# Sharing the last FFN group's residual tail between VectorE, ScalarE and GpSimd, with a reordered first attention step and a shorter PE warm-up

A Trainium2 kernel in raw Bass, reviewed for correctness before it was run.

## The reference

~~~python
import numpy as np
import jax
import jax.numpy as jnp
def _softmax(x, axis=-1):
    return jax.nn.softmax(x, axis=axis)
def _gelu(x):
    return jax.nn.gelu(x, approximate=True)
def _silu(x):
    return jax.nn.silu(x)
def _sigmoid(x):
    return jax.nn.sigmoid(x)
def _layernorm(x, axis=-1, eps=1e-05):
    m = jnp.mean(x, axis=axis, keepdims=True)
    v = jnp.var(x, axis=axis, keepdims=True)
    return (x - m) / jnp.sqrt(v + eps)
def _scatter_add(tgt, idx, src, axis=0):
    return tgt.at[idx].add(src)
def _segment_sum(src, seg, n):
    return jax.ops.segment_sum(src, seg, n)
kernel_name = 'mk_flamingo_gated_d1_seqx_r4_462b58'
def setup_inputs(seed: int=0):
    np.random.seed(seed)
    _w = jnp.asarray
    def _rec_inputs():
        import jax
        import jax.numpy as jnp
        _rk = jax.random.key(seed)
        x = 7.22e-05 + 1 * jax.random.normal(jax.random.fold_in(_rk, 1), (16, 128, 512), jnp.float32)
        _lenS = 128 - jax.random.randint(jax.random.fold_in(_rk, 7), (16,), 0, max(1, 128 // 4) + 1, jnp.int32)
        _lenS2 = 128 - jax.random.randint(jax.random.fold_in(_rk, 8), (16,), 0, max(1, 128 // 4) + 1, jnp.int32)
        _ctx_512P = jax.random.normal(jax.random.fold_in(_rk, 11), (16, 16, 128), jnp.float32)
        _ctx_512c = jax.random.dirichlet(jax.random.fold_in(_rk, 511), 0.3 * jnp.ones((16,), jnp.float32), (16, 128))
        _ctx_512t = jnp.einsum('bsk,bkd->bsd', _ctx_512c, _ctx_512P)
        _ctx_512t = _ctx_512t * jax.lax.rsqrt(jnp.mean(jnp.square(_ctx_512t)) + 1e-12) * 0.953939
        ctx_512 = -0.000514642 + 1.00011 * (_ctx_512t + 0.3 * jax.random.normal(jax.random.fold_in(_rk, 611), (16, 128, 128), jnp.float32))
        _g = jax.random.normal(jax.random.fold_in(_rk, 9001), (2, 1), jnp.float32)
        _g = jnp.sign(_g) * jnp.maximum(jnp.abs(_g), 1.0) + (_g == 0) * 1.0
        g_xattn = _g[0]
        g_ffn = _g[1]
        return (x, ctx_512, g_xattn, g_ffn)
    x, ctx_512, g_xattn, g_ffn = _rec_inputs()
    def _L0_xattn_setup():
        import jax, jax.numpy as jnp
        import numpy as np
        N_HEADS = 16
        N_KV_HEADS = 4
        ROPE_THETA = 10000.0
        EPS = 1e-05
        def _rms_norm(x, w):
            var = jnp.mean(x * x, axis=-1, keepdims=True)
            return x * jax.lax.rsqrt(var + EPS) * w
        def _rope_sin_cos(T, head_dim, dtype):
            inv_freq = 1.0 / ROPE_THETA ** (jnp.arange(0, head_dim, 2, dtype=jnp.float32) / head_dim)
            t = jnp.arange(T, dtype=jnp.float32)
            freqs = jnp.outer(t, inv_freq)
            emb = jnp.concatenate([freqs, freqs], -1)
            return (jnp.sin(emb).astype(dtype)[None, None], jnp.cos(emb).astype(dtype)[None, None])
        def _rotate_half(x):
            h = x.shape[-1] // 2
            x1, x2 = (x[..., :h], x[..., h:])
            return jnp.concatenate([-x2, x1], axis=-1)
        key = jax.random.key(seed)
        ks = jax.random.split(key, 6)
        B, T, C = (2, 512, 512)
        Ckv = C // N_HEADS * N_KV_HEADS
        return {'q': jax.random.normal(ks[0], (B, T, C), jnp.float32), 'k': jax.random.normal(ks[1], (B, T, Ckv), jnp.float32), 'v': jax.random.normal(ks[2], (B, T, Ckv), jnp.float32), 'q_norm_w': jnp.ones((C,), jnp.float32), 'k_norm_w': jnp.ones((Ckv,), jnp.float32), 'w_out': jax.random.normal(ks[3], (C, C), jnp.float32) * C ** (-0.5)}
    _L0_xattn_all = _L0_xattn_setup()
    _L0_xattn_in = {k: v for k, v in _L0_xattn_all.items() if k in ('q_norm_w', 'k_norm_w', 'w_out')}
    del _L0_xattn_all
    def _L0_ffn_setup():
        import jax, jax.numpy as jnp
        import numpy as np
        key = jax.random.key(seed)
        k1, k2, k3, k4, k5 = jax.random.split(key, 5)
        B, L, H, N = (2, 512, 512, 2048)
        x = jax.random.normal(k1, (B, L, H), dtype=jnp.float32)
        W0 = jax.random.normal(k2, (N, H), dtype=jnp.float32) * (1.0 / np.sqrt(H))
        bias0 = jax.random.normal(k3, (N,), dtype=jnp.float32) * 0.02
        W1 = jax.random.normal(k4, (H, N), dtype=jnp.float32) * (1.0 / np.sqrt(N))
        bias1 = jax.random.normal(k5, (H,), dtype=jnp.float32) * 0.02
        return {'x': x, 'W0': W0, 'bias0': bias0, 'W1': W1, 'bias1': bias1}
    _L0_ffn_all = _L0_ffn_setup()
    _L0_ffn_in = {k: v for k, v in _L0_ffn_all.items() if k in ('W0', 'bias0', 'W1', 'bias1')}
    del _L0_ffn_all
    return {'x': x, 'ctx_512': ctx_512, 'g_xattn': g_xattn, 'g_ffn': g_ffn, 'L0_xattn_q_norm_w': _L0_xattn_in['q_norm_w'], 'L0_xattn_k_norm_w': _L0_xattn_in['k_norm_w'], 'L0_xattn_w_out': _L0_xattn_in['w_out'], 'L0_ffn_W0': _L0_ffn_in['W0'], 'L0_ffn_bias0': _L0_ffn_in['bias0'], 'L0_ffn_W1': _L0_ffn_in['W1'], 'L0_ffn_bias1': _L0_ffn_in['bias1']}
def reference(x, ctx_512, g_xattn, g_ffn, L0_xattn_q_norm_w, L0_xattn_k_norm_w, L0_xattn_w_out, L0_ffn_W0, L0_ffn_bias0, L0_ffn_W1, L0_ffn_bias1):
    import jax
    import jax.numpy as jnp
    def _L0_xattn_ref(q, k, v, q_norm_w, k_norm_w, w_out):
        import jax, jax.numpy as jnp
        import numpy as np
        N_HEADS = 16
        N_KV_HEADS = 4
        ROPE_THETA = 10000.0
        EPS = 1e-05
        def _rms_norm(x, w):
            var = jnp.mean(x * x, axis=-1, keepdims=True)
            return x * jax.lax.rsqrt(var + EPS) * w
        def _rope_sin_cos(T, head_dim, dtype):
            inv_freq = 1.0 / ROPE_THETA ** (jnp.arange(0, head_dim, 2, dtype=jnp.float32) / head_dim)
            t = jnp.arange(T, dtype=jnp.float32)
            freqs = jnp.outer(t, inv_freq)
            emb = jnp.concatenate([freqs, freqs], -1)
            return (jnp.sin(emb).astype(dtype)[None, None], jnp.cos(emb).astype(dtype)[None, None])
        def _rotate_half(x):
            h = x.shape[-1] // 2
            x1, x2 = (x[..., :h], x[..., h:])
            return jnp.concatenate([-x2, x1], axis=-1)
        B, T, C = q.shape
        hd = C // N_HEADS
        g = N_HEADS // N_KV_HEADS
        q = _rms_norm(q, q_norm_w)
        k = _rms_norm(k, k_norm_w)
        q = q.reshape(B, T, N_HEADS, hd).transpose(0, 2, 1, 3)
        k = k.reshape(B, T, N_KV_HEADS, hd).transpose(0, 2, 1, 3)
        v = v.reshape(B, T, N_KV_HEADS, hd).transpose(0, 2, 1, 3)
        sin, cos = _rope_sin_cos(T, hd, q.dtype)
        q = q * cos + _rotate_half(q) * sin
        k = k * cos + _rotate_half(k) * sin
        qg = q.reshape(B, N_KV_HEADS, g, T, hd)
        scale = 1.0 / jnp.sqrt(jnp.asarray(hd, q.dtype))
        scores = jnp.einsum('bgnqd,bgkd->bgnqk', qg, k) * scale
        causal = jnp.tril(jnp.ones((T, T), bool))
        scores = jnp.where(causal, scores, jnp.asarray(-1e+30, scores.dtype))
        attn = jax.nn.softmax(scores, axis=-1)
        out = jnp.einsum('bgnqk,bgkd->bgnqd', attn, v)
        out = out.reshape(B, N_HEADS, T, hd).transpose(0, 2, 1, 3).reshape(B, T, C)
        return out @ w_out.T
    def _L0_ffn_ref(x, W0, bias0, W1, bias1):
        import jax, jax.numpy as jnp
        import numpy as np
        B, L, H = x.shape
        X = x.reshape(-1, H).astype(jnp.float16)
        D = jnp.dot(X.astype(jnp.float32), W0.T) + bias0
        D = jax.nn.gelu(D, approximate=False).astype(jnp.float16)
        E = jnp.dot(D.astype(jnp.float32), W1.T) + bias1
        return E.astype(jnp.float16).reshape(B, L, H)
    x = x + jnp.tanh(g_xattn[0]) * _L0_xattn_ref(_layernorm(x, axis=-1), ctx_512, ctx_512, L0_xattn_q_norm_w, L0_xattn_k_norm_w, L0_xattn_w_out)
    x = x + jnp.tanh(g_ffn[0]) * _L0_ffn_ref(_layernorm(x, axis=-1), L0_ffn_W0, L0_ffn_bias0, L0_ffn_W1, L0_ffn_bias1)
    return x
_drawn_inputs = setup_inputs
def setup_inputs(seed=0):
    import zlib
    import numpy as np
    out = dict(_drawn_inputs(seed))
    spreads = {'L0_xattn_q_norm_w': (1.0, 0.2), 'L0_xattn_k_norm_w': (1.0, 0.2)}
    factors = {'L0_ffn_bias0': 5.697, 'L0_ffn_bias1': 4.069}
    for name, (base, spread) in spreads.items():
        noise = np.random.default_rng([zlib.crc32(name.encode()), seed]).standard_normal(out[name].shape)
        drawn = base * np.exp(spread * noise) if base else spread * noise
        out[name] = jnp.asarray(drawn.astype(out[name].dtype))
    for name, factor in factors.items():
        out[name] = (out[name] * factor).astype(out[name].dtype)
    return out
~~~

## The kernel before

This version passed the check below.

~~~python
from contextlib import ExitStack
import numpy as np
import concourse.bass as bass
from concourse import mybir
P = 128
SEQS = 16
D = 512
HEADS = 16
GROUPS = 4
PER_GROUP = HEADS // GROUPS
HD = D // HEADS
KV = GROUPS * HD
QK = D + KV
HALF = HD // 2
F = 2048
KC = D // P
FC = F // P
TILES = 4
TOKENS = TILES * P
FFN_GROUPS = SEQS // TILES
EPS = 1e-5
THETA = 10000.0
MASKED = -1e30
W0_PART = 1024
W0_PARTS = KC * F // W0_PART
W1_PART = 2
WARM_UP = 6
W1_PARTS = FC // W1_PART
FP32 = mybir.dt.float32
FP32R = mybir.dt.float32r
FP16 = mybir.dt.float16
ALU = mybir.AluOpType
ACT = mybir.ActivationFunctionType
def build(nc, x, ctx, g_xattn, g_ffn, q_norm_w, k_norm_w, w_out_t, w0_t, bias0_in, w1_t, bias1_in, cos, sin, out):
    stack = ExitStack()
    with stack:
        def sem(name):
            return stack.enter_context(nc.semaphore(name))
        def sb(name, shape, dt=FP32, where=stack):
            return where.enter_context(nc.sbuf_tensor(name, shape, dt))
        x_all = sb("x_all", [P, SEQS, D])
        w0_hi = sb("w0_hi", [P, KC * F], FP32R)
        w0_lo = sb("w0_lo", [P, KC * F], FP32R)
        w0_raw = sb("w0_raw", [P, W0_PART])
        w1_raw = sb("w1_raw", [P, 2, W1_PART * D])
        x2_sums = sb("x2_sums", [P, SEQS, 6])
        gates = sb("gates", [P, 2])
        tanh_gates = sb("tanh_gates", [P, 2])
        minus_half = sb("minus_half", [P, SEQS])
        ident16 = sb("ident16", [P, P], FP16)
        bias0 = sb("bias0", [P, FC])
        bias1 = sb("bias1", [P, D])
        x2_moments = sb("x2_moments", [P, SEQS, 2])
        x2_radicand = sb("x2_radicand", [P, SEQS])
        x2_rnorm = sb("x2_rnorm", [P, SEQS])
        x_normed = sb("x_normed", [P, TILES, D], FP16)
        x_t = sb("x_t", [P, KC, TOKENS], FP32R)
        banks = [stack.enter_context(nc.psum_tensor(f"bank{i}", [P, D], FP32)) for i in range(8)]
        x_banks = [bank[:, :].bitcast(FP16).rearrange("p (a t) -> p a t", a=2) for bank in banks[:2]]
        ps_hidden = banks[2:4]
        x_landed = [sem(f"x_landed{u}") for u in range(2)]
        w0_landed = sem("w0_landed")
        w0_hi_done = sem("w0_hi_done")
        w0_split = sem("w0_split")
        w1_landed = [sem(f"w1_landed{u}") for u in range(2)]
        bias_landed = sem("bias_landed")
        x2_aggregated = sem("x2_aggregated")
        x2_radicand_made = sem("x2_radicand_made")
        x2_rnorm_made = sem("x2_rnorm_made")
        x_normed_made = sem("x_normed_made")
        x_transposed = sem("x_transposed")
        x_copied = sem("x_copied")
        hidden_summed = sem("hidden_summed")
        hidden_rounded = sem("hidden_rounded")
        def x2_statistics(dve, first, end):
            for b in range(first, end):
                last = nc.vector.bn_aggr(x2_moments[:, b, :], x2_sums[:, b, :])
            last.then_inc(x2_aggregated, 1)
            dve.wait_ge(x2_aggregated, 2 if first else 1)
            nc.vector.tensor_scalar(x2_radicand[:, first:end], x2_moments[:, first:end, 1], EPS, None, ALU.add)\
                .then_inc(x2_radicand_made, 1)
        def x2_inverse_root(pool, first, end):
            pool.wait_ge(x2_radicand_made, 2 if first else 1)
            nc.gpsimd.tensor_tensor(x2_rnorm[:, first:end], x2_radicand[:, first:end], minus_half[:, first:end],
                                    ALU.pow).then_inc(x2_rnorm_made, 1)
        def normalise_x2(dve, group):
            after(dve, x_transposed, 2 * group)
            for t in range(TILES):
                nc.vector.tensor_scalar(x_normed[:, t, :], tile(x_all, group, t), tile(x2_moments, group, t)[:, 0:1],
                                        column(x2_rnorm, group, t), ALU.subtract, ALU.mult).then_inc(x_normed_made, 1)
        def transpose_x(pe, group):
            after(pe, x_copied, 2 * group)
            pe.wait_ge(x_normed_made, TILES * group + TILES)
            for k in range(KC):
                for t in range(TILES):
                    last = nc.tensor.transpose(x_banks[k // 2][:, k % 2, t * P:(t + 1) * P],
                                               x_normed[:, t, k * P:(k + 1) * P], ident16[:, :])
                if k % 2:
                    last.then_inc(x_transposed, 1)
        def copy_x_t_dve(dve, group):
            dve.wait_ge(x_transposed, 2 * group + 1)
            after(dve, hidden_summed, FC * group)
            nc.vector.tensor_copy(x_t[:, 0:2, :], x_banks[0]).then_inc(x_copied, 1)
        def copy_x_t_act(act, group):
            act.wait_ge(x_transposed, 2 * group + 2)
            after(act, hidden_summed, FC * group)
            nc.scalar.activation(x_t[:, 2:4, :], x_banks[1], ACT.Copy).then_inc(x_copied, 1)
        def first_product(pe, group, f):
            after(pe, hidden_rounded, group * FC + f - 1)
            if isinstance(group, int) and group == 0 and f in (0, FC // 2):
                pe.wait_ge(w0_split, W0_PARTS if f else W0_PARTS - 1)
            for k in range(KC):
                for half in (w0_hi, w0_lo):
                    last = nc.tensor.matmul(ps_hidden[f % 2][:, :], half[:, k * F + f * P:k * F + (f + 1) * P],
                                            x_t[:, k, :], start=(k == 0 and half is w0_hi),
                                            stop=(k == KC - 1 and half is w0_lo))
            last.then_inc(hidden_summed, 1)
        attention(nc, sem, banks, x, ctx, g_xattn, g_ffn, q_norm_w, k_norm_w, w_out_t, w0_t, w1_t, cos, sin,
                  x_all, w0_hi, w0_lo, w0_raw, w1_raw, x2_sums, gates, tanh_gates, minus_half, ident16,
                  x_landed, w0_landed, w0_hi_done, w0_split, w1_landed, bias0_in, bias1_in, bias0, bias1, bias_landed,
                  x2_statistics, x2_inverse_root, normalise_x2, transpose_x, copy_x_t_dve, copy_x_t_act, first_product,
                  x2_rnorm_made, x_copied)
        feed_forward(nc, sem, banks, w1_t, out, x_all, w0_hi, w0_lo, w1_raw, tanh_gates, bias0, bias1, x_t, w1_landed,
                     bias_landed, x2_rnorm_made, x_copied, hidden_summed, hidden_rounded, x2_sums,
                     x2_statistics, x2_inverse_root, normalise_x2, transpose_x, copy_x_t_dve, copy_x_t_act,
                     first_product)
def after(eng, semaphore, value):
    if not (isinstance(value, int) and value <= 0):
        eng.wait_ge(semaphore, value)
def tile(tensor, group, t):
    if isinstance(group, int):
        return tensor[:, group * TILES + t, :]
    return tensor[:, bass.ds(group * TILES + t, 1), :].rearrange("p a c -> p (a c)")
def column(tensor, group, t):
    if isinstance(group, int):
        return tensor[:, group * TILES + t:group * TILES + t + 1]
    return tensor[:, bass.ds(group * TILES + t, 1)]
def attention(nc, sem, banks, x, ctx, g_xattn, g_ffn, q_norm_w, k_norm_w, w_out_t, w0_t, w1_t, cos_in, sin_in,
              x_all, w0_hi, w0_lo, w0_raw, w1_raw, x2_sums, gates, tanh_gates, minus_half, ident16,
              x_landed, w0_landed, w0_hi_done, w0_split, w1_landed, bias0_in, bias1_in, bias0, bias1, bias_landed,
              x2_statistics, x2_inverse_root, normalise_x2, transpose_x, copy_x_t_dve, copy_x_t_act, first_product,
              x2_rnorm_made, x_copied):
    stack = ExitStack()
    with stack:
        def sb(name, shape, dt=FP32):
            return stack.enter_context(nc.sbuf_tensor(name, shape, dt))
        cos = sb("cos", [P, HD])
        sin = sb("sin", [P, HD])
        norm_w = sb("norm_w", [P, QK])
        rope_cos = sb("rope_cos", [P, QK])
        rope_sin = sb("rope_sin", [P, QK])
        causal = sb("causal", [P, P])
        ident = sb("ident", [P, P])
        w_out = sb("w_out", [P, PER_GROUP, D])
        ctx_all = sb("ctx_all", [P, SEQS, KV])
        x_sums = sb("x_sums", [P, 2, 6])
        k_sums = sb("k_sums", [P, 2, 6])
        x_moments = sb("x_moments", [P, 2, 2])
        k_moments = sb("k_moments", [P, 2, 2])
        k_square = sb("k_square", [P, 2, 1])
        radicand = sb("radicand", [P, 2, 2])
        rnorm = sb("rnorm", [P, 2, 2])
        qk_normed = sb("qk_normed", [P, 2, QK])
        qk_cos = sb("qk_cos", [P, QK])
        qk_sin = sb("qk_sin", [P, QK])
        qk_roped = sb("qk_roped", [P, 2, QK])
        v_tile = sb("v_tile", [P, 2, KV])
        q_t = sb("q_t", [P, 2, D])
        k_diag = sb("k_diag", [P, 2, GROUPS * P])
        probs = sb("probs", [P, 2, HEADS * P])
        minus_max = sb("minus_max", [P, 2, HEADS])
        prob_sum = sb("prob_sum", [P, 2, HEADS])
        inv_sum = sb("inv_sum", [P, 2, HEADS])
        inv_wide = sb("inv_wide", [P, D])
        probs_t = sb("probs_t", [P, PER_GROUP, GROUPS * P])
        inv_sum_t = sb("inv_sum_t", [P, D])
        mixed_t = sb("mixed_t", [P, D])
        wait_slots = sb("wait_slots", [P, 1 + PER_GROUP])
        ones = sb("ones", [P, D])
        ps_scores = banks[:PER_GROUP]
        ps_mixed, ps_proj = banks[6:]
        probs_t_banks = banks[4:6] + ps_scores[2:]
        const_landed = sem("const_landed")
        gates_landed = sem("gates_landed")
        w_out_landed = sem("w_out_landed")
        const_zeroed = sem("const_zeroed")
        const_made = sem("const_made")
        cos_made = sem("cos_made")
        rope_made = sem("rope_made")
        gates_made = sem("gates_made")
        summed = sem("summed")
        aggregated = sem("aggregated")
        squared = sem("squared")
        radicand_made = sem("radicand_made")
        rnorm_made = sem("rnorm_made")
        normed = sem("normed")
        rope_products = sem("rope_products")
        roped = sem("roped")
        v_staged = sem("v_staged")
        qk_transposed = sem("qk_transposed")
        q_copied = sem("q_copied")
        k_copied = sem("k_copied")
        scored = sem("scored")
        masked = sem("masked")
        exped = sem("exped")
        inverted = sem("inverted")
        inv_widened = sem("inv_widened")
        k_zeroed = sem("k_zeroed")
        probs_transposed = sem("probs_transposed")
        probs_copied = [sem(f"probs_copied{u}") for u in range(2)]
        inv_transposed = sem("inv_transposed")
        inv_copied = sem("inv_copied")
        values_applied = sem("values_applied")
        divided = sem("divided")
        projected = sem("projected")
        residual_added = sem("residual_added")
        x2_summed = sem("x2_summed")
        class At:
            def __init__(self, b, half, u):
                self.b, self.half, self.u = b, half, u
        def at(b):
            return At(b, b // 2, b % 2) if 0 <= b < SEQS else None
        def seq(tensor, b):
            return tensor[:, b, :] if isinstance(b, int) else tensor[:, bass.ds(b, 1), :].rearrange("p a c -> p (a c)")
        def steps(eng, step):
            for b in range(2):
                step(lambda k: at(b + k))
            with eng.Fori(1, SEQS // 2 - 1) as i:
                for u in range(2):
                    step(lambda k: At(2 * i + u + k, i + (u + k) // 2, (u + k) % 2))
            for b in range(SEQS - 2, SEQS + 1):
                step(lambda k: at(b + k))
        block = stack.enter_context(nc.Block())
        @block.sync
        def _(sp):
            def load(c):
                after(sp, x_landed[c.u], 32 * c.half)
                sp.dma_start(seq(x_all, c.b), x_of(c.b)).then_inc(x_landed[c.u], 16)
                sp.dma_start(seq(ctx_all, c.b), ctx_of(c.b)).then_inc(x_landed[c.u], 16)
            def x_of(b):
                return x[b, :, :] if isinstance(b, int) else x[bass.ds(b, 1), :, :].rearrange("a p c -> (a p) c")
            def ctx_of(b):
                return ctx[b, :, :] if isinstance(b, int) else ctx[bass.ds(b, 1), :, :].rearrange("a p c -> (a p) c")
            load(at(0))
            sp.dma_start(norm_w[:, 0:D], q_norm_w.partition_broadcast(P)).then_inc(const_landed, 16)
            load(at(1))
            sp.dma_start(w_out[:, :, :].rearrange("p n c -> p (n c)"), w_out_t).then_inc(w_out_landed, 16)
            with sp.Fori(1, SEQS // 2) as i:
                load(At(2 * i, i, 0))
                load(At(2 * i + 1, i, 1))
            sp.dma_start(bias0[:, :], bias0_in).then_inc(bias_landed, 16)
            sp.dma_start(bias1[:, :], bias1_in.partition_broadcast(P)).then_inc(bias_landed, 16)
            per_row = F // W0_PART
            for n in range(W0_PARTS):
                after(sp, w0_split, n)
                k, h = n // per_row, n % per_row
                sp.dma_start(w0_raw[:, :], w0_t[k * P:(k + 1) * P, h * W0_PART:(h + 1) * W0_PART])\
                    .then_inc(w0_landed, 16)
            for n in range(2):
                load_w1(sp, w1_t, w1_raw, w1_landed, n)
        @block.gpsimd
        def _(pool):
            nc.gpsimd.memset(ident[:, :], 0.0).then_inc(const_zeroed, 1)
            nc.gpsimd.memset(ident16[:, :], 0.0).then_inc(const_zeroed, 1)
            nc.gpsimd.memset(causal[:, :], 0.0).then_inc(const_zeroed, 1)
            nc.gpsimd.memset(minus_half[:, :], -0.5).then_inc(const_made, 1)
            nc.gpsimd.memset(ones[:, :], 1.0).then_inc(const_made, 1)
            nc.gpsimd.memset(k_diag[:, :, :], 0.0).then_inc(k_zeroed, 1)
            pool.wait_ge(const_zeroed, 3)
            for m in (ident, ident16):
                nc.gpsimd.affine_select(out=m[:, :], in_=m[:, :], compare_op=ALU.not_equal, fill=1.0, base=0,
                                        pattern=[[-1, P]], channel_multiplier=1).then_inc(const_made, 1)
            nc.gpsimd.affine_select(out=causal[:, :], in_=causal[:, :], compare_op=ALU.is_ge, fill=MASKED, base=0,
                                    pattern=[[-1, P]], channel_multiplier=1).then_inc(const_made, 1)
            pool.wait_ge(const_made, 5)
            def inverse_roots(c):
                pool.wait_ge(radicand_made, 2 * c.b + 2)
                nc.gpsimd.tensor_tensor(rnorm[:, c.u, :], radicand[:, c.u, :], minus_half[:, 0:2], ALU.pow)\
                    .then_inc(rnorm_made, 1)
                pool.wait_ge(normed, 2 * c.b + 2)
            def rope_sines(c, halves_made):
                halves = qk_normed[:, c.u, :].rearrange("p (h s d) -> p h s d", s=2, d=HALF)
                table = rope_sin[:, :].rearrange("p (h s d) -> p h s d", s=2, d=HALF)
                turned = qk_sin[:, :].rearrange("p (h s d) -> p h s d", s=2, d=HALF)
                for s in halves_made:
                    nc.gpsimd.tensor_tensor(turned[:, :, s, :], halves[:, :, 1 - s, :], table[:, :, s, :], ALU.mult)\
                        .then_inc(rope_products, 1)
            def prepare(c):
                inverse_roots(c)
                pool.wait_ge(roped, c.b)
                nc.gpsimd.tensor_tensor(qk_cos[:, :], qk_normed[:, c.u, :], rope_cos[:, :], ALU.mult)\
                    .then_inc(rope_products, 1)
                rope_sines(c, (0, 1))
                pool.wait_ge(rope_products, 3 * c.b + 3)
                after(pool, qk_transposed, 2 * c.b - 2)
                nc.gpsimd.tensor_tensor(qk_roped[:, c.u, :], qk_cos[:, :], qk_sin[:, :], ALU.add).then_inc(roped, 1)
            def stage_values(c):
                after(pool, values_applied, c.b - 1)
                nc.gpsimd.tensor_copy(v_tile[:, c.u, :], seq(ctx_all, c.b)).then_inc(v_staged, 1)
            def widen(c):
                pool.wait_ge(inverted, c.b + 1)
                after(pool, inv_transposed, c.b)
                nc.gpsimd.tensor_tensor(inv_wide[:, :].rearrange("p (h d) -> p h d", d=HD),
                                        inv_sum[:, c.u, :].unsqueeze(2).to_broadcast([P, HEADS, HD]),
                                        ones[:, :].rearrange("p (h d) -> p h d", d=HD), ALU.mult)\
                    .then_inc(inv_widened, 1)
            def step(s):
                back, nxt = s(-1), s(1)
                if back:
                    widen(back)
                if nxt:
                    prepare(nxt)
                    stage_values(nxt)
                if not nxt and s(0):
                    x2_inverse_root(pool, 0, TILES)
            inverse_roots(at(0))
            pool.wait_ge(rope_made, 3)
            rope_sines(at(0), (1,))
            stage_values(at(0))
            steps(pool, step)
        @block.scalar
        def _(act):
            act.dma_start(cos[:, :], cos_in).then_inc(const_landed, 16)
            act.dma_start(sin[:, :], sin_in).then_inc(const_landed, 16)
            act.dma_start(norm_w[:, D:QK], k_norm_w.partition_broadcast(P)).then_inc(const_landed, 16)
            act.dma_start(gates[:, 0:1], g_xattn.partition_broadcast(P)).then_inc(gates_landed, 16)
            act.dma_start(gates[:, 1:2], g_ffn.partition_broadcast(P)).then_inc(gates_landed, 16)
            act.wait_ge(gates_landed, 32)
            nc.scalar.activation(tanh_gates[:, :], gates[:, :], ACT.Tanh).then_inc(gates_made, 1)
            def copy_probs_t(c, n):
                act.wait_ge(probs_transposed, PER_GROUP * c.b + n + 1)
                after(act, values_applied, c.b)
                nc.scalar.activation(probs_t[:, n, :], probs_t_banks[n][:, :], ACT.Copy).then_inc(probs_copied[0], 1)
            def exponentials(c, heads):
                for h in heads:
                    act.wait_ge(masked, HEADS * c.b + h + 1)
                    row = probs[:, c.u, h * P:(h + 1) * P]
                    nc.scalar.activation(row, row, ACT.Exp, bias=minus_max[:, c.u, h:h + 1], scale=-1.0,
                                         accum_out=prob_sum[:, c.u, h:h + 1]).then_inc(exped, 1)
            def step(s):
                front, back = s(0), s(-1)
                if front:
                    c = front
                    act.wait_ge(qk_transposed, 2 * c.b + 1)
                    nc.scalar.activation(q_t[:, c.u, :], ps_mixed[:, :], ACT.Copy).then_inc(q_copied, 1)
                    if back:
                        act.wait_ge(qk_transposed, 2 * c.b + 2)
                        for g in range(GROUPS):
                            rows = slice(g * HD, (g + 1) * HD)
                            nc.scalar.activation(k_diag[rows, c.u, g * P:(g + 1) * P], ps_scores[0][rows, 0:P],
                                                 ACT.Copy).then_inc(k_copied, 1)
                if back:
                    copy_probs_t(back, 0)
                    copy_probs_t(back, 2)
                if front:
                    exponentials(front, range(PER_GROUP))
                if back:
                    act.wait_ge(inv_transposed, back.b + 1)
                    after(act, divided, back.b)
                    nc.scalar.activation(inv_sum_t[:, :], ps_proj[:, :], ACT.Copy).then_inc(inv_copied, 1)
                if front:
                    exponentials(front, range(PER_GROUP, HEADS))
                else:
                    copy_x_t_act(act, 0)
            act.wait_ge(k_zeroed, 1)
            steps(act, step)
            nc.scalar.activation(wait_slots[:, 0:1], tanh_gates[:, 0:1], ACT.Gelu)
        @block.vector
        def _(dve):
            def carry_waits(slot):
                nc.vector.memset(wait_slots[:, slot:slot + 1], 0.0)
            def moments(c):
                dve.wait_ge(x_landed[c.u], 32 * c.half + 32)
                nc.vector.bn_stats(x_sums[:, c.u, :], seq(x_all, c.b)).then_inc(summed, 1)
                nc.vector.bn_stats(k_sums[:, c.u, :], seq(ctx_all, c.b)).then_inc(summed, 1)
                dve.wait_ge(summed, 2 * c.b + 2)
                carry_waits(PER_GROUP)
                nc.vector.bn_aggr(x_moments[:, c.u, :], x_sums[:, c.u, :]).then_inc(aggregated, 1)
                nc.vector.bn_aggr(k_moments[:, c.u, :], k_sums[:, c.u, :]).then_inc(aggregated, 1)
                dve.wait_ge(aggregated, 2 * c.b + 2)
                mean, var = k_moments[:, c.u, 0:1], k_moments[:, c.u, 1:2]
                nc.vector.scalar_tensor_tensor(k_square[:, c.u, :], mean, mean, var, ALU.mult, ALU.add)\
                    .then_inc(squared, 1)
                nc.vector.tensor_scalar(radicand[:, c.u, 0:1], x_moments[:, c.u, 1:2], HD * (1 + EPS), HD * EPS * EPS,
                                        ALU.mult, ALU.add).then_inc(radicand_made, 1)
                dve.wait_ge(squared, c.b + 1)
                nc.vector.tensor_scalar(radicand[:, c.u, 1:2], k_square[:, c.u, :], EPS, None, ALU.add)\
                    .then_inc(radicand_made, 1)
            def normalise(c):
                dve.wait_ge(rnorm_made, c.b + 1)
                after(dve, roped, c.b - 1)
                nc.vector.tensor_scalar(qk_normed[:, c.u, 0:D].rearrange("p (n g d) -> p g n d", g=GROUPS, d=HD),
                                        seq(x_all, c.b).rearrange("p (g n d) -> p g n d", g=GROUPS, d=HD), x_moments[:, c.u, 0:1],
                                        rnorm[:, c.u, 0:1], ALU.subtract, ALU.mult).then_inc(normed, 1)
                nc.vector.tensor_scalar(qk_normed[:, c.u, D:QK], seq(ctx_all, c.b), rnorm[:, c.u, 1:2], None,
                                        ALU.mult).then_inc(normed, 1)
            def mask_and_max(c, heads):
                if 0 in heads:
                    after(dve, probs_transposed, PER_GROUP * c.b - PER_GROUP)
                for n in heads:
                    dve.wait_ge(scored, PER_GROUP * c.b + n + 1)
                    carry_waits(n)
                    for g in range(GROUPS):
                        h = n * GROUPS + g
                        nc.vector.tensor_tensor_reduce(
                            out=probs[:, c.u, h * P:(h + 1) * P], in0=ps_scores[n][:, g * P:(g + 1) * P],
                            in1=causal[:, :], scale=-1.0, scalar=3.0e38, op0=ALU.add, op1=ALU.min,
                            accum_out=minus_max[:, c.u, h:h + 1]).then_inc(masked, 1)
            def copy_probs_t(c, n):
                dve.wait_ge(probs_transposed, PER_GROUP * c.b + n + 1)
                after(dve, values_applied, c.b)
                nc.vector.tensor_copy(probs_t[:, n, :], probs_t_banks[n][:, :]).then_inc(probs_copied[1], 1)
            def split_w0(n):
                if isinstance(n, int):
                    hi, lo = (t[:, n * W0_PART:(n + 1) * W0_PART] for t in (w0_hi, w0_lo))
                else:
                    hi, lo = (t[:, bass.ds(n * W0_PART, W0_PART)] for t in (w0_hi, w0_lo))
                dve.wait_ge(w0_landed, 16 * n + 16)
                nc.vector.tensor_copy(hi, w0_raw[:, :]).then_inc(w0_hi_done, 1)
                dve.wait_ge(w0_hi_done, n + 1)
                nc.vector.tensor_tensor(lo, w0_raw[:, :], hi.bitcast(FP32), ALU.subtract).then_inc(w0_split, 1)
            def sum_x2(c):
                dve.wait_ge(residual_added, c.b + 1)
                nc.vector.bn_stats(seq(x2_sums, c.b), seq(x_all, c.b)).then_inc(x2_summed, 1)
            def step(s):
                front, back, nxt = s(0), s(-1), s(1)
                if back:
                    dve.wait_ge(exped, HEADS * back.b + HEADS)
                    after(dve, inv_widened, back.b - 1)
                    nc.vector.reciprocal(inv_sum[:, back.u, :], prob_sum[:, back.u, :]).then_inc(inverted, 1)
                    copy_probs_t(back, 1)
                    copy_probs_t(back, 3)
                if front and back:
                    mask_and_max(front, (0,))
                if nxt:
                    normalise(nxt)
                if front and not back:
                    mask_and_max(front, (0,))
                if not front:
                    sum_x2(s(-2))
                if front:
                    mask_and_max(front, (1,))
                if back:
                    dve.wait_ge(values_applied, back.b + 1)
                    dve.wait_ge(inv_copied, back.b + 1)
                    nc.vector.tensor_tensor(mixed_t[:, :], ps_mixed[:, :], inv_sum_t[:, :], ALU.mult)\
                        .then_inc(divided, 1)
                if front:
                    mask_and_max(front, (2, 3))
                    if s(-2):
                        sum_x2(s(-2))
                if s(2):
                    moments(s(2))
                if front and front.u and s(-2) and nxt:
                    split_w0(front.half - 1)
                if nxt and not s(2):
                    split_w0(W0_PARTS - 2)
                if nxt and not s(2):
                    x2_statistics(dve, 0, TILES)
                if front and not nxt:
                    dve.wait_ge(x2_rnorm_made, 1)
                    normalise_x2(dve, 0)
                if not front:
                    copy_x_t_dve(dve, 0)
                    split_w0(W0_PARTS - 1)
                if back:
                    dve.wait_ge(projected, back.b + 1)
                    nc.vector.scalar_tensor_tensor(seq(x_all, back.b), ps_proj[:, :], tanh_gates[:, 0:1],
                                                   seq(x_all, back.b), ALU.mult, ALU.add).then_inc(residual_added, 1)
            moments(at(0))
            dve.wait_ge(const_landed, 64)
            w3 = norm_w[:, :].rearrange("p (h s d) -> p h s d", s=2, d=HALF)
            s3 = sin[:, :].rearrange("p (s d) -> p s d", s=2).unsqueeze(1)
            rs = rope_sin[:, :].rearrange("p (h s d) -> p h s d", s=2, d=HALF)
            n = QK // HD
            nc.vector.tensor_tensor(rope_cos[:, :].rearrange("p (h e) -> p h e", e=HD),
                                    norm_w[:, :].rearrange("p (h e) -> p h e", e=HD),
                                    cos[:, :].unsqueeze(1).to_broadcast([P, n, HD]), ALU.mult).then_inc(rope_made, 1)
            for s in range(2):
                nc.vector.tensor_tensor(rs[:, :, s, :], w3[:, :, 1 - s, :],
                                        s3[:, :, s, :].to_broadcast([P, n, HALF]), ALU.mult).then_inc(rope_made, 1)
            normalise(at(0))
            dve.wait_ge(normed, 2)
            dve.wait_ge(rope_made, 3)
            nc.vector.tensor_tensor(qk_cos[:, :], qk_normed[:, 0, :], rope_cos[:, :], ALU.mult).then_inc(rope_products, 1)
            nc.vector.tensor_tensor(qk_sin[:, :].rearrange("p (h s d) -> p h s d", s=2, d=HALF)[:, :, 0, :],
                                    qk_normed[:, 0, :].rearrange("p (h s d) -> p h s d", s=2, d=HALF)[:, :, 1, :],
                                    rs[:, :, 0, :], ALU.mult).then_inc(rope_products, 1)
            dve.wait_ge(rope_products, 3)
            nc.vector.tensor_tensor(qk_roped[:, 0, :], qk_cos[:, :], qk_sin[:, :], ALU.add).then_inc(roped, 1)
            dve.wait_ge(k_zeroed, 1)
            dve.wait_ge(qk_transposed, 2)
            for g in range(GROUPS):
                rows = slice(g * HD, (g + 1) * HD)
                nc.vector.tensor_copy(k_diag[rows, 0, g * P:(g + 1) * P], ps_scores[0][rows, 0:P]).then_inc(k_copied, 1)
            moments(at(1))
            dve.wait_ge(const_made, 5)
            dve.wait_ge(gates_made, 1)
            steps(dve, step)
        @block.tensor
        def _(pe):
            def transpose_qk(c):
                pe.wait_ge(roped, c.b + 1)
                after(pe, divided, c.b - 1)
                for n in range(PER_GROUP):
                    last = nc.tensor.transpose(ps_mixed[:, n * P:(n + 1) * P], qk_roped[:, c.u, n * P:(n + 1) * P], ident[:, :])
                last.then_inc(qk_transposed, 1)
                after(pe, masked, HEADS * c.b)
                nc.tensor.transpose(ps_scores[0][:, 0:P], qk_roped[:, c.u, D:QK], ident[:, :])\
                    .then_inc(qk_transposed, 1)
            def scores(c, heads):
                if 0 in heads:
                    pe.wait_ge(q_copied, c.b + 1)
                    pe.wait_ge(k_copied, GROUPS * (c.b + 1))
                for n in heads:
                    nc.tensor.matmul(ps_scores[n][:, :], q_t[:, c.u, n * P:(n + 1) * P], k_diag[:, c.u, :],
                                     start=True, stop=True).then_inc(scored, 1)
            def transpose_probs(c):
                for n in range(PER_GROUP):
                    pe.wait_ge(exped, HEADS * c.b + GROUPS * (n + 1))
                    if n < 2:
                        after(pe, probs_copied[n], 2 * c.b)
                    for g in range(GROUPS):
                        h = n * GROUPS + g
                        last = nc.tensor.transpose(probs_t_banks[n][:, g * P:(g + 1) * P],
                                                   probs[:, c.u, h * P:(h + 1) * P], ident[:, :])
                    last.then_inc(probs_transposed, 1)
            def transpose_inv_sum(c):
                pe.wait_ge(inv_widened, c.b + 1)
                after(pe, residual_added, c.b)
                for n in range(PER_GROUP):
                    last = nc.tensor.transpose(ps_proj[:, n * P:(n + 1) * P], inv_wide[:, n * P:(n + 1) * P], ident[:, :])
                last.then_inc(inv_transposed, 1)
            def apply_values(c, front):
                pe.wait_ge(v_staged, c.b + 1)
                for u in range(2):
                    pe.wait_ge(probs_copied[u], 2 * c.b + 2)
                if front:
                    pe.wait_ge(q_copied, front.b + 1)
                by_group = probs_t[:, :, :].rearrange("p n (g q) -> p g n q", g=GROUPS)
                for g in range(GROUPS):
                    rows = slice(g * HD, (g + 1) * HD)
                    last = nc.tensor.matmul(ps_mixed[rows, :], v_tile[:, c.u, rows], by_group[:, g, :, :],
                                            start=True, stop=True)
                last.then_inc(values_applied, 1)
            def project(c):
                pe.wait_ge(divided, c.b + 1)
                for n in range(PER_GROUP):
                    last = nc.tensor.matmul(ps_proj[:, :], mixed_t[:, n * P:(n + 1) * P], w_out[:, n, :],
                                            start=(n == 0), stop=(n == PER_GROUP - 1))
                last.then_inc(projected, 1)
            def step(s):
                front, back = s(0), s(-1)
                if front:
                    transpose_qk(front)
                if back:
                    transpose_probs(back)
                if front:
                    scores(front, (0, 1))
                else:
                    transpose_x(pe, 0)
                if back:
                    transpose_inv_sum(back)
                    apply_values(back, front)
                if front:
                    scores(front, (2, 3))
                if back:
                    project(back)
            pe.wait_ge(k_zeroed, 1)
            for _ in range(WARM_UP):
                nc.tensor.matmul(ps_proj[:, :], k_diag[:, 0, 0:P], k_diag[:, 1, :], start=True, stop=True)
            pe.wait_ge(const_made, 5)
            pe.wait_ge(w_out_landed, 16)
            steps(pe, step)
            pe.wait_ge(x_copied, 2)
            first_product(pe, 0, 0)
def load_w1(sp, w1_t, w1_raw, w1_landed, n):
    view = w1_t.rearrange("(m a p) c -> m p a c", a=W1_PART, p=P)
    sp.dma_start(w1_raw[:, n % 2, :].rearrange("p (a c) -> p a c", a=W1_PART), view[n, :, :, :])\
        .then_inc(w1_landed[n % 2], 16)
def feed_forward(nc, sem, banks, w1_t, out, x_all, w0_hi, w0_lo, w1_raw, tanh_gates, bias0, bias1, x_t, w1_landed,
                 bias_landed, x2_rnorm_made, x_copied, hidden_summed, hidden_rounded, x2_sums,
                 x2_statistics, x2_inverse_root, normalise_x2, transpose_x, copy_x_t_dve, copy_x_t_act, first_product):
    stack = ExitStack()
    with stack:
        def sb(name, shape, dt=FP32):
            return stack.enter_context(nc.sbuf_tensor(name, shape, dt))
        w1_hi = sb("w1_hi", [P, FC * D], FP32R)
        w1_lo = sb("w1_lo", [P, FC * D], FP32R)
        hidden16 = sb("hidden16", [P, 2, TOKENS], FP16)
        hidden = [sb(f"hidden{i}", [P, TOKENS], FP32R) for i in range(3)]
        ffn16 = sb("ffn16", [P, TILES, D], FP16)
        ps_hidden, ps_out = banks[2:4], banks[4:]
        hidden_ready = sem("hidden_ready")
        hidden_used = sem("hidden_used")
        w1_hi_done = sem("w1_hi_done")
        last_summed = sem("last_summed")
        w1_split = sem("w1_split")
        tile_summed = sem("tile_summed")
        ffn_rounded = sem("ffn_rounded")
        out_ready = sem("out_ready")
        stored = sem("stored")
        block = stack.enter_context(nc.Block())
        @block.sync
        def _(sp):
            for n in range(2, W1_PARTS):
                sp.wait_ge(w1_split, n - 1)
                load_w1(sp, w1_t, w1_raw, w1_landed, n)
            with sp.Fori(0, FFN_GROUPS) as group:
                for t in range(TILES):
                    sp.wait_ge(out_ready, group * TILES + t + 1)
                    sp.dma_start(out[bass.ds(group * TILES + t, 1), :, :].rearrange("a p c -> (a p) c"),
                                 tile(x_all, group, t)).then_inc(stored, 16)
            sp.wait_ge(stored, 16 * SEQS)
        @block.gpsimd
        def _(pool):
            x2_inverse_root(pool, TILES, SEQS)
        @block.scalar
        def _(act):
            def activate(group, f):
                step = group * FC + f
                act.wait_ge(hidden_summed, step + 1)
                nc.scalar.activation(hidden16[:, f % 2, :], ps_hidden[f % 2][:, :], ACT.Gelu,
                                     bias=bias0[:, f:f + 1]).then_inc(hidden_rounded, 1)
                act.wait_ge(hidden_rounded, step + 1)
                if f >= 3:
                    act.wait_ge(hidden_used, (FC - 1) * group + f - 2)
                else:
                    after(act, tile_summed, TILES * group)
                nc.scalar.activation(hidden[f % 3][:, :], hidden16[:, f % 2, :], ACT.Copy).then_inc(hidden_ready, 1)
            act.wait_ge(bias_landed, 32)
            for f in range(FC):
                activate(0, f)
            with act.Fori(1, FFN_GROUPS) as group:
                copy_x_t_act(act, group)
                for f in range(FC):
                    activate(group, f)
        @block.vector
        def _(dve):
            def split_w1(n):
                part = slice(n * W1_PART * D, (n + 1) * W1_PART * D)
                dve.wait_ge(w1_landed[n % 2], 16 * (n // 2) + 16)
                nc.vector.tensor_copy(w1_hi[:, part], w1_raw[:, n % 2, :]).then_inc(w1_hi_done, 1)
                dve.wait_ge(w1_hi_done, n + 1)
                nc.vector.tensor_tensor(w1_lo[:, part], w1_raw[:, n % 2, :], w1_hi[:, part].bitcast(FP32),
                                        ALU.subtract).then_inc(w1_split, 1)
            def round_tile(group, t):
                dve.wait_ge(tile_summed, TILES * group + t + 1)
                nc.vector.tensor_tensor(ffn16[:, t, :], ps_out[t][:, :], bias1[:, :], ALU.add).then_inc(ffn_rounded, 1)
            def add_residual(group, t):
                dve.wait_ge(ffn_rounded, TILES * group + t + 1)
                row = tile(x_all, group, t)
                nc.vector.scalar_tensor_tensor(row, ffn16[:, t, :], tanh_gates[:, 1:2], row, ALU.mult, ALU.add)\
                    .then_inc(out_ready, 1)
            def finish(group):
                for t in range(TILES):
                    round_tile(group, t)
                for t in range(TILES):
                    add_residual(group, t)
                dve.wait_ge(out_ready, TILES * group + TILES)
            def last_finish(group):
                for t in range(TILES):
                    round_tile(group, t)
                    add_residual(group, t)
            split_w1(0)
            nc.vector.bn_stats(x2_sums[:, SEQS - 1, :], x_all[:, SEQS - 1, :]).then_inc(last_summed, 1)
            split_w1(1)
            dve.wait_ge(last_summed, 1)
            x2_statistics(dve, TILES, SEQS)
            for n in range(2, W1_PARTS):
                split_w1(n)
            dve.wait_ge(x2_rnorm_made, 2)
            dve.wait_ge(bias_landed, 32)
            with dve.Fori(0, FFN_GROUPS - 1) as group:
                normalise_x2(dve, group + 1)
                copy_x_t_dve(dve, group + 1)
                finish(group)
            last_finish(FFN_GROUPS - 1)
        @block.tensor
        def _(pe):
            def second_product(group, f, t, last_of_block):
                if f == 0 and t == 0:
                    after(pe, ffn_rounded, TILES * group)
                for half in (w1_hi, w1_lo):
                    last = nc.tensor.matmul(ps_out[t][:, :], hidden[f % 3][:, t * P:(t + 1) * P],
                                            half[:, f * D:(f + 1) * D], start=(f == 0 and half is w1_hi),
                                            stop=(f == FC - 1 and half is w1_lo))
                if f == FC - 1:
                    last.then_inc(tile_summed, 1)
                elif last_of_block:
                    last.then_inc(hidden_used, 1)
            def second_products(group, f):
                pe.wait_ge(hidden_ready, group * FC + f + 1)
                pe.wait_ge(w1_split, f // W1_PART + 1)
                for t in range(TILES):
                    second_product(group, f, t, t == TILES - 1)
            def products(group):
                pe.wait_ge(x_copied, 2 * group + 2)
                for f in range(FC):
                    if f or not isinstance(group, int):
                        first_product(pe, group, f)
                    if f:
                        second_products(group, f - 1)
                    if f == FC // 2:
                        transpose_x(pe, group + 1)
                second_products(group, FC - 1)
            def last_products(group):
                pe.wait_ge(x_copied, 2 * group + 2)
                for f in range(FC):
                    first_product(pe, group, f)
                    if 0 < f < FC - 2:
                        second_products(group, f - 1)
                second_products(group, FC - 3)
                for t in range(TILES):
                    for f in range(FC - 2, FC):
                        if t == 0:
                            pe.wait_ge(hidden_ready, group * FC + f + 1)
                        second_product(group, f, t, t == TILES - 1)
            products(0)
            with pe.Fori(1, FFN_GROUPS - 1) as group:
                products(group)
            last_products(FFN_GROUPS - 1)
def rope_tables():
    inv_freq = np.float32(1.0) / np.float32(THETA) ** (np.arange(0, HD, 2, dtype=np.float32) / np.float32(HD))
    freqs = np.outer(np.arange(P, dtype=np.float32), inv_freq.astype(np.float32)).astype(np.float32)
    cos = np.concatenate([np.cos(freqs), np.cos(freqs)], -1).astype(np.float32)
    sin = np.concatenate([-np.sin(freqs), np.sin(freqs)], -1).astype(np.float32)
    return cos, sin
def kernel(x, ctx_512, g_xattn, g_ffn, L0_xattn_q_norm_w, L0_xattn_k_norm_w, L0_xattn_w_out, L0_ffn_W0,
           L0_ffn_bias0, L0_ffn_W1, L0_ffn_bias1):
    import concourse.bacc as bacc
    from concourse.bass_utils import run_bass_kernel_spmd
    cos, sin = rope_tables()
    w_out_t = np.asarray(L0_xattn_w_out).T.reshape(GROUPS, PER_GROUP, HD, D).transpose(0, 2, 1, 3)
    arrays = {
        "x": x, "ctx": ctx_512, "g_xattn": g_xattn, "g_ffn": g_ffn,
        "q_norm_w": np.asarray(L0_xattn_q_norm_w).reshape(GROUPS, PER_GROUP, HD).transpose(1, 0, 2).reshape(D), "k_norm_w": L0_xattn_k_norm_w,
        "w_out_t": w_out_t.reshape(P, PER_GROUP * D),
        "w0_t": np.asarray(L0_ffn_W0).T,
        "bias0": np.asarray(L0_ffn_bias0).reshape(FC, P).T,
        "w1_t": np.asarray(L0_ffn_W1).T,
        "bias1": L0_ffn_bias1, "cos": cos, "sin": sin,
    }
    arrays = {f"in_{k}": np.ascontiguousarray(v) for k, v in arrays.items()}
    nc = bacc.Bacc("TRN2", target_bir_lowering=False, num_devices=1)
    args = [nc.dram_tensor(k, v.shape, mybir.dt.from_np(v.dtype), kind="ExternalInput").ap() for k, v in arrays.items()]
    out = nc.dram_tensor("out_0", (SEQS, P, D), FP32, kind="ExternalOutput").ap()
    build(nc, *args, out)
    r = run_bass_kernel_spmd(nc, [arrays], core_ids=[0])
    return r.results[0]["out_0"]
~~~

## The change

After the last matmuls, VectorE alone had to round four tiles, gate them, and add them to the residual. The change moves tiles 0 and 2 of the last group to ScalarE, which multiplies by the gate into `ffn_gated`, and to GpSimd, which adds the residual. VectorE keeps the rounding of all four tiles and the residual add of tiles 1 and 3. The first attention step now takes the mask-and-max of its first four heads before normalising the next sequence, as every later step already does, and one warm-up matmul is dropped.

~~~diff
--- before.py
+++ after.py
@@ -23,9 +23,9 @@
 MASKED = -1e30
 W0_PART = 1024
 W0_PARTS = KC * F // W0_PART
 W1_PART = 2
-WARM_UP = 6
+WARM_UP = 5
 W1_PARTS = FC // W1_PART
 FP32 = mybir.dt.float32
 FP32R = mybir.dt.float32r
 FP16 = mybir.dt.float16
@@ -429,14 +429,12 @@
                     after(dve, inv_widened, back.b - 1)
                     nc.vector.reciprocal(inv_sum[:, back.u, :], prob_sum[:, back.u, :]).then_inc(inverted, 1)
                     copy_probs_t(back, 1)
                     copy_probs_t(back, 3)
-                if front and back:
+                if front:
                     mask_and_max(front, (0,))
                 if nxt:
                     normalise(nxt)
-                if front and not back:
-                    mask_and_max(front, (0,))
                 if not front:
                     sum_x2(s(-2))
                 if front:
                     mask_and_max(front, (1,))
@@ -589,8 +587,9 @@
         w1_lo = sb("w1_lo", [P, FC * D], FP32R)
         hidden16 = sb("hidden16", [P, 2, TOKENS], FP16)
         hidden = [sb(f"hidden{i}", [P, TOKENS], FP32R) for i in range(3)]
         ffn16 = sb("ffn16", [P, TILES, D], FP16)
+        ffn_gated = sb("ffn_gated", [P, TILES // 2, D])
         ps_hidden, ps_out = banks[2:4], banks[4:]
         hidden_ready = sem("hidden_ready")
         hidden_used = sem("hidden_used")
         w1_hi_done = sem("w1_hi_done")
@@ -598,24 +597,37 @@
         w1_split = sem("w1_split")
         tile_summed = sem("tile_summed")
         ffn_rounded = sem("ffn_rounded")
         out_ready = sem("out_ready")
+        gated = sem("gated")
+        pool_out_ready = sem("pool_out_ready")
         stored = sem("stored")
         block = stack.enter_context(nc.Block())
         @block.sync
         def _(sp):
             for n in range(2, W1_PARTS):
                 sp.wait_ge(w1_split, n - 1)
                 load_w1(sp, w1_t, w1_raw, w1_landed, n)
-            with sp.Fori(0, FFN_GROUPS) as group:
+            with sp.Fori(0, FFN_GROUPS - 1) as group:
                 for t in range(TILES):
                     sp.wait_ge(out_ready, group * TILES + t + 1)
                     sp.dma_start(out[bass.ds(group * TILES + t, 1), :, :].rearrange("a p c -> (a p) c"),
                                  tile(x_all, group, t)).then_inc(stored, 16)
+            group = FFN_GROUPS - 1
+            for t in range(TILES):
+                if t % 2:
+                    sp.wait_ge(out_ready, group * TILES + t // 2 + 1)
+                else:
+                    sp.wait_ge(pool_out_ready, t // 2 + 1)
+                sp.dma_start(out[group * TILES + t, :, :], tile(x_all, group, t)).then_inc(stored, 16)
             sp.wait_ge(stored, 16 * SEQS)
         @block.gpsimd
         def _(pool):
             x2_inverse_root(pool, TILES, SEQS)
+            for t in range(0, TILES, 2):
+                pool.wait_ge(gated, t // 2 + 1)
+                row = tile(x_all, FFN_GROUPS - 1, t)
+                nc.gpsimd.tensor_tensor(row, ffn_gated[:, t // 2, :], row, ALU.add).then_inc(pool_out_ready, 1)
         @block.scalar
         def _(act):
             def activate(group, f):
                 step = group * FC + f
@@ -634,8 +646,12 @@
             with act.Fori(1, FFN_GROUPS) as group:
                 copy_x_t_act(act, group)
                 for f in range(FC):
                     activate(group, f)
+            for t in range(0, TILES, 2):
+                act.wait_ge(ffn_rounded, TILES * (FFN_GROUPS - 1) + t + 1)
+                nc.scalar.activation(ffn_gated[:, t // 2, :], ffn16[:, t, :], ACT.Copy, scale=tanh_gates[:, 1:2])\
+                    .then_inc(gated, 1)
         @block.vector
         def _(dve):
             def split_w1(n):
                 part = slice(n * W1_PART * D, (n + 1) * W1_PART * D)
@@ -660,9 +676,10 @@
                 dve.wait_ge(out_ready, TILES * group + TILES)
             def last_finish(group):
                 for t in range(TILES):
                     round_tile(group, t)
-                    add_residual(group, t)
+                    if t % 2:
+                        add_residual(group, t)
             split_w1(0)
             nc.vector.bn_stats(x2_sums[:, SEQS - 1, :], x_all[:, SEQS - 1, :]).then_inc(last_summed, 1)
             split_w1(1)
             dve.wait_ge(last_summed, 1)
~~~

## The check

The check is the build for the chip, then a run in the instruction-level simulator with its race detector on. The run must end, and the outputs must be finite and agree with the reference within bounds. The ways it can end:

A. it passes
B. a data race: two accesses to the same memory (SBUF, PSUM or DRAM) that nothing orders, a PSUM bank conflict among them
C. a semaphore race: a wait that different increments can meet, or an increment or clear that is not ordered with a wait and can change what the wait sees
D. deadlock or hang: instructions wait on each other for ever, whether the build finds the cycle, the simulator stops, or the run times out
E. NaN or inf turns up in an output or on the way
F. wrong values: finite, but they differ from the reference by more than the check allows
G. a read of memory that was never written or still holds another tile's data, or an access out of bounds
H. the build refuses the kernel: no space, an operand or instruction that the hardware rules do not allow, or a check of the builder such as low-precision accumulation
I. the chip stops the program with an error

## The review, before the run

**Semaphore counts in the last group.** `out_ready` gains 4 in each of groups 0 to 2, which makes 12. `last_finish` then calls `add_residual` only for t = 1 and 3, giving 13 and 14. SP waits for `group * TILES + t // 2 + 1`, which is 13 at t = 1 and 14 at t = 3. `gated` reaches 1 and 2 on ScalarE, and GpSimd waits for `t // 2 + 1`, which is 1 and 2. `pool_out_ready` reaches 1 and 2, and SP waits for 1 and 2. SP's loop now covers three groups (12 stores), and the static tail adds 4. `stored` therefore still reaches 256, the value of the final wait. Each of the new or changed compute semaphores is raised by one engine, in order.

**`ffn16`.** VectorE writes slot t in `round_tile(3, t)`, raising `ffn_rounded` to 13 + t. ScalarE waits for `TILES * (FFN_GROUPS - 1) + t + 1`, which is 13 for t = 0 and 15 for t = 2. No later group overwrites the slots. The reads of group 2 were by VectorE itself, ahead of `dve.wait_ge(out_ready, ...)`.

**`ffn_gated`.** ScalarE writes a full `[P, 512]` row per tile. GpSimd reads it after `gated`. Its two slots are each used once, so there is no reuse and no unwritten read.

**`x_all` rows 12 and 14.** GpSimd reads and rewrites them in place. The earlier reader is `normalise_x2(dve, 3)`. Its increments of `x_normed_made` lead through PE, ScalarE, PE, `tile_summed`, `round_tile`, `ffn_rounded` and `gated` to GpSimd. VectorE touches only rows 13 and 15 at the end. The stores wait for the matching semaphore.

**Deadlock in the tail.** ScalarE reaches its new waits only after the last `activate`, so PE already has every `hidden_ready`. VectorE waits for nothing that the new ScalarE or GpSimd code produces. GpSimd finishes `x2_inverse_root` before its first new wait.

**First attention step.** Only step 0 has `front` without `back`, so only there does the order change. `mask_and_max(front, (0,))` needs `scored` ≥ 1. That needs `q_copied` ≥ 1 and `k_copied` ≥ 4, and VectorE makes the four `k_copied` increments before `steps`. Neither depends on `normalise(at(1))`. GpSimd's `prepare(at(1))` waits for `normed` ≥ 4, and PE's step 1 waits for `roped` ≥ 2. Both simply come later. `rnorm_made` ≥ 2 comes from GpSimd's `inverse_roots(at(1))`, which waits only for `radicand_made` ≥ 4 from `moments(at(1))`, which has already run.

**Warm-up.** The five products go to `ps_proj` and nobody reads them; the first `transpose_inv_sum` overwrites the bank.

**SBUF space.** The common tensors take about 125,968 bytes per partition. The FFN tensors rise from 77,824 to 81,920, giving 207,888. The attention phase already takes about 209,228 and was accepted, so the new peak stays below the old one. `ffn_gated` reuses the addresses of part of `inv_sum_t`, of `mixed_t`, `wait_slots` and part of `ones`. Their last uses lie a whole phase earlier.

**PSUM.** The new instructions touch no PSUM, so GpSimd stays within its limits. VectorE still reads `ps_out[t]` only after `tile_summed`.

**Operands and numerics.** The new activation is `ACT.Copy` with fp16 input, fp32 output and `scale=tanh_gates[:, 1:2]`. The Trainium skill's "ScalarE: Activation LUTs" allows scale as a per-partition `[128,1]` pointer. Column 1 is the FFN gate, written long before. The split product and add stay in fp32, so the result differs from the fused form by at most a rounding. GpSimd's `tensor_tensor` add has matching shapes, all starting at partition 0.

**Least trusted place.** It is the `ACT.Copy` with a pointer scale. The code has used `Copy` only with its default scale, so a builder restriction there is the remaining risk. The documented scale operand makes that unlikely.

Chances: A 94%, B 2%, C 0.5%, D 0.5%, E 0.5%, F 1%, G 0.5%, H 1%, I 0%.

Forecast: A.

## The result

The version passed the check.

## An earlier try

An earlier version of this change was refused by the build:

~~~text
ValueError: I-1733: Engine Pool is invalid for TensorScalarPtr instruction. Must be DVE. A scalar_tensor_tensor runs only on the Vector engine (DVE), and the compiler refuses the program. Use nc.vector.scalar_tensor_tensor
  line 761, in kernel: build(nc, *args, out)
  line 123, in build: feed_forward(nc, sem, banks, w1_t, out, x_all, w0_hi, w0_lo, w1_raw, tanh_gates, bias0, bias1, x_t, w1_landed,
  line 621, in feed_forward: @block.gpsimd
  line 628, in _: nc.gpsimd.scalar_tensor_tensor(row, ffn16[:, t, :], tanh_gates[:, 1:2], row, ALU.mult, ALU.add)\
~~~

From that version to this one:

~~~diff
--- before.py
+++ after.py
@@ -588,6 +588,7 @@
         hidden16 = sb("hidden16", [P, 2, TOKENS], FP16)
         hidden = [sb(f"hidden{i}", [P, TOKENS], FP32R) for i in range(3)]
         ffn16 = sb("ffn16", [P, TILES, D], FP16)
+        ffn_gated = sb("ffn_gated", [P, TILES // 2, D])
         ps_hidden, ps_out = banks[2:4], banks[4:]
         hidden_ready = sem("hidden_ready")
         hidden_used = sem("hidden_used")
@@ -597,6 +598,7 @@
         tile_summed = sem("tile_summed")
         ffn_rounded = sem("ffn_rounded")
         out_ready = sem("out_ready")
+        gated = sem("gated")
         pool_out_ready = sem("pool_out_ready")
         stored = sem("stored")
         block = stack.enter_context(nc.Block())
@@ -621,12 +623,10 @@
         @block.gpsimd
         def _(pool):
             x2_inverse_root(pool, TILES, SEQS)
-            group = FFN_GROUPS - 1
             for t in range(0, TILES, 2):
-                pool.wait_ge(ffn_rounded, TILES * group + t + 1)
-                row = tile(x_all, group, t)
-                nc.gpsimd.scalar_tensor_tensor(row, ffn16[:, t, :], tanh_gates[:, 1:2], row, ALU.mult, ALU.add)\
-                    .then_inc(pool_out_ready, 1)
+                pool.wait_ge(gated, t // 2 + 1)
+                row = tile(x_all, FFN_GROUPS - 1, t)
+                nc.gpsimd.tensor_tensor(row, ffn_gated[:, t // 2, :], row, ALU.add).then_inc(pool_out_ready, 1)
         @block.scalar
         def _(act):
             def activate(group, f):
@@ -647,6 +647,10 @@
                 copy_x_t_act(act, group)
                 for f in range(FC):
                     activate(group, f)
+            for t in range(0, TILES, 2):
+                act.wait_ge(ffn_rounded, TILES * (FFN_GROUPS - 1) + t + 1)
+                nc.scalar.activation(ffn_gated[:, t // 2, :], ffn16[:, t, :], ACT.Copy, scale=tanh_gates[:, 1:2])\
+                    .then_inc(gated, 1)
         @block.vector
         def _(dve):
             def split_w1(n):
~~~

## Which parts matter

Each of these was run through the same check:

- the change without its part at lines 614 to 618 (from `sp.wait_ge(stored, 16 * SEQS)`) of the kernel before: deadlocked ("DeadlockException: Deadlock detected! / simulate(): machine quiescent with 5 timeline(s) still parked — deadlock: /   core 0 I-3177: parked on SemWait { wait: SyncWait { sync_type: semaphore, id: 162, ant_name: Some("stored"), wait_mode: sem_ge_imm, wait_value: Some(256), wait_reg: None }, receive_overhead_ns: 0 }")
- the change without its part at lines 638 to 664 (from `@block.vector`) of the kernel before: deadlocked ("DeadlockException: Deadlock detected! / simulate(): machine quiescent with 7 timeline(s) still parked — deadlock: /   core 0 I-1720: parked on SemWait { wait: SyncWait { sync_type: semaphore, id: 161, ant_name: Some("pool_out_ready"), wait_mode: sem_ge_imm, wait_value: Some(1), wait_reg: None }, receive_overhead_ns: 0 }")

## Why

The change passes because each handoff it adds has one producer and a matching count. The two runs with a part left out show that the waits on the stores and on the gated tiles hang when their producers are missing.

**Residual chain for tiles 0 and 2.** The order of work is as follows:
- VectorE rounds tile t in `round_tile` and raises `ffn_rounded` to 13 + t.
- ScalarE waits for 13 at t = 0 and 15 at t = 2, through `act.wait_ge(ffn_rounded, TILES * (FFN_GROUPS - 1) + t + 1)`. It writes `ffn_gated` and raises `gated`.
- GpSimd waits for `gated` at 1 and 2, adds into `x_all`, and raises `pool_out_ready`.
- SP waits for that before the store.

The run without the part at lines 638 to 664 left out both the ScalarE loop and the `if t % 2:`. In code order, SP reaches `sp.wait_ge(pool_out_ready, t // 2 + 1)` after its three looped groups. The increment sits on GpSimd's `tensor_tensor`, behind `pool.wait_ge(gated, t // 2 + 1)`, and nothing now raises `gated`. The tool shows a wait parked on `pool_out_ready` at 1. GpSimd's own wait is deduced from the code.

**Store count.** `with sp.Fori(0, FFN_GROUPS - 1)` gives 12 stores, or 192. The four static stores bring `stored` to 256. The run without the part at lines 614 to 618 dropped those static stores along with GpSimd's loop. SP then stood at `sp.wait_ge(stored, 16 * SEQS)` with 192 possible, and the tool reports `wait_value: Some(256)`.

**Tiles 1 and 3.** `out_ready` is 12 after group 2, and `last_finish` adds two. SP's `group * TILES + t // 2 + 1` asks for 13 and 14. The loop's old form, `t + 1`, would ask for 16 at t = 3 and hang (not run). Keeping VectorE's add on every tile beside GpSimd's would have both engines add the gated tile into rows 12 and 14, with no order between the two engines (not run).

**Rows 12 and 14 of `x_all`.** GpSimd overwrites them in place. The last reader before that is `normalise_x2` for group 3. PE consumes its result through `x_normed_made`, and the chain continues to `tile_summed`, `ffn_rounded` and `gated`.

**Engine and instruction.** The earlier try used `nc.gpsimd.scalar_tensor_tensor`, and the build refused it: "Engine Pool is invalid for TensorScalarPtr instruction. Must be DVE." The passing version splits the work. ScalarE multiplies by the gate through `scale=tanh_gates[:, 1:2]`, and GpSimd does a plain `tensor_tensor` add, an instruction it already ran in `prepare`, and with a multiply in `widen`. The extra buffer costs 4,096 bytes per partition. The FFN peak of 207,888 bytes stays under attention's 209,228.

**First attention step.** Only step 0 changes its order. `mask_and_max` waits for `scored` at 1. PE's matmul for it waits for `q_copied` at 1 from ScalarE and `k_copied` at 4, which VectorE raises before `steps`. None of these waits for `normalise(at(1))`, so delaying it closes no cycle. The same move would hang if the first scores needed anything from `normalise(at(1))` (not run).

The evidence does not test the reorder or `WARM_UP = 5` on their own. It also does not show whether the kernel became faster.

## On a chip

The pass leaves open whether the tail is really shared in time on a chip. The Trainium skill's "SBUF — State Buffer" says a VectorE instruction with two SBUF inputs contends with a GpSimd instruction that reads SBUF, and the code has such a pair in `add_residual` and GpSimd's `tensor_tensor`. That rests on the skill page and the code; it concerns speed, and nothing shown measures it.

## The review in hindsight

The forecast of A was right. The deciding step was counting every semaphore of the last group against its waits: `out_ready` at 13 and 14, `gated` and `pool_out_ready` at 1 and 2, and `stored` at 256. The two runs with parts left out hang at waits in that list, `stored` at 256 and `pool_out_ready` at 1.

The paragraph on the first attention step followed the moved wait back to `q_copied` and `k_copied`, which closed the deadlock question without a run.

The least trusted place was a builder rule on `ACT.Copy` with a pointer scale. The build accepted it. A builder rule did stop the earlier try, but on GpSimd's instruction. For GpSimd's add the review checked shapes, start partitions, the fp32 type and that no PSUM is touched, but not whether the engine takes the instruction. The line that best supports its legality is an existing one, though not in place: `nc.gpsimd.tensor_tensor(qk_roped[:, c.u, :], qk_cos[:, :], qk_sin[:, :], ALU.add)`, which the passing version before already ran. This is a small gap and did not change the result.

## What to carry to other kernels

When work on some tiles moves to another engine, recount every semaphore those tiles used to raise, and check the final wait against the total of looped and peeled stores. In the two runs with parts left out, a missing share showed up as a hang. Check also that the new engine accepts the instruction itself: a fused scalar-tensor-tensor was refused on GpSimd, while a ScalarE scale followed by a GpSimd `tensor_tensor` add was accepted.
